# A change to a kernel

A Trainium2 kernel in Tile. Each change is traced through the code before it is run; then its result is given, and at the end why.

## The inputs

From the reference program:

~~~python
kernel_name = 'mk_adj_seq_d4_adj_256_b119c5'
~~~

The reference program's inputs, by name, type and shape:

~~~text
x: float32 [3327, 256]
adj: int32 [3327, 3327]
L0_gnn_Wt: float32 [64, 256]
L0_gnn_bt: float32 [64]
L0_gnn_Wa: float32 [1, 64]
L0_gnn_ba: float32 [1]
L0_gnn_Wp: float32 [256, 64]
L0_gnn_bp: float32 [256]
L0_gnn_gamma: float32 [256]
L0_gnn_beta: float32 [256]
L1_gnn_w_qkv: float32 [256, 768]
L1_gnn_w_proj: float32 [256, 256]
L1_gnn_b_proj: float32 [256]
L1_gnn_w1: float32 [256, 1024]
L1_gnn_b1: float32 [1024]
L1_gnn_w2: float32 [1024, 256]
L1_gnn_b2: float32 [256]
L1_gnn_g1: float32 [256]
L1_gnn_be1: float32 [256]
L1_gnn_g2: float32 [256]
L1_gnn_be2: float32 [256]
L2_gnn_w_qkv: float32 [256, 768]
L2_gnn_w_proj: float32 [256, 256]
L2_gnn_b_proj: float32 [256]
L2_gnn_w1: float32 [256, 1024]
L2_gnn_b1: float32 [1024]
L2_gnn_w2: float32 [1024, 256]
L2_gnn_b2: float32 [256]
L2_gnn_g1: float32 [256]
L2_gnn_be1: float32 [256]
L2_gnn_g2: float32 [256]
L2_gnn_be2: float32 [256]
L3_gnn_w_qkv: float32 [256, 768]
L3_gnn_w_proj: float32 [256, 256]
L3_gnn_b_proj: float32 [256]
L3_gnn_w1: float32 [256, 1024]
L3_gnn_b1: float32 [1024]
L3_gnn_w2: float32 [1024, 256]
L3_gnn_b2: float32 [256]
L3_gnn_g1: float32 [256]
L3_gnn_be1: float32 [256]
L3_gnn_g2: float32 [256]
L3_gnn_be2: float32 [256]
~~~

## The kernel

This version passes the check below. Parts that the changes do not touch are left out, as marked.

~~~python
from contextlib import ExitStack
import concourse.bass as bass
import concourse.tile as tile
from concourse import mybir
from concourse.masks import make_identity
from concourse._compat import with_exitstack
FP = mybir.dt.float32
BF = mybir.dt.bfloat16
I32 = mybir.dt.int32
AF = mybir.ActivationFunctionType
ALU = mybir.AluOpType
AX = mybir.AxisListType
PSUM = bass.MemoryType.PSUM
DRAM = bass.MemoryType.DRAM
P = 128
N = 3327
D = 256
HEADS = 8
HD = D // HEADS
FF = 1024
H0 = 64
LAYERS = (1, 2, 3)
# ... lines 23 to 26 left out
NB = (N + P - 1) // P
# ... lines 28 to 31 left out
TB = 4
U32 = mybir.dt.uint32
CAPS = [40, 24, 22, 21, 20, 20, 19, 19, 18, 18, 17, 17, 17,
# ... lines 35 to 41 left out
GS = 4
NBUF = 10
CB = 4
FAR = 2.0 ** 100
@with_exitstack
def general_path(ctx: ExitStack, tc: tile.TileContext, ins, out: bass.AP):
# ... lines 48 to 51 left out
    ps_tr = ctx.enter_context(tc.tile_pool(name="ps_tr", bufs=2, space=PSUM))
    ps_acc = ctx.enter_context(tc.tile_pool(name="ps_acc", bufs=2, space=PSUM))
    small = ctx.enter_context(tc.tile_pool(name="small", bufs=4))
# ... lines 55 to 77 left out
    with tc.tile_pool(name="l0", bufs=1) as l0, tc.tile_pool(name="l0w", bufs=2) as l0w:
# ... lines 79 to 83 left out
        at = {}
# ... lines 85 to 94 left out
        pt = ps_tr.tile([P, TB, P], FP, tag="tr", name="pt_w")
# ... lines 96 to 100 left out
        def over_partitions(name, n):
            t = l0.tile([P, n], FP, name=f"b_{name}")
            ps = ps_acc.tile([P, D], FP, tag="acc", name=f"pb_{name}")
# ... lines 104 to 112 left out
        for blocks in GROUPS:
# ... lines 114 to 123 left out
            for j, i in enumerate(blocks):
                r = ROWS[i]
                ps = ps_acc.tile([P, D], FP, tag="acc", name=f"ph_{i}")
# ... lines 127 to 147 left out
        for i in range(NB):
# ... lines 149 to 157 left out
            for k0 in range(0, NB, 8):
                ks = list(range(k0, min(k0 + 8, NB)))
                pt = ps_tr.tile([P, 8, P], BF, tag="tr", name=f"ptb_{i}_{k0}")
# ... lines 161 to 204 left out
        for i in range(NB):
            r = ROWS[i]
            pt = ps_tr.tile([P, TB, P], FP, tag="tr", name=f"ptn_{i}")
# ... lines 208 to 210 left out
            ps = ps_acc.tile([P, D], FP, tag="acc", name=f"pp_{i}")
# ... lines 212 to 218 left out
    keep = ctx.enter_context(tc.tile_pool(name="keep", bufs=1))
    wts = ctx.enter_context(tc.tile_pool(name="wts", bufs=1))
# ... lines 221 to 223 left out
    work = ctx.enter_context(tc.tile_pool(name="work", bufs=2))
# ... lines 225 to 227 left out
    def load_weights(L):
# ... lines 229 to 241 left out
        pt = ps_tr.tile([P, TB, P], FP, tag="tr", name=f"ptc_{L}")
# ... lines 243 to 248 left out
    def norm_T(dst, src_ps, gain, shift, n):
        for c in range(2):
            nc.scalar.activation(dst[:, c, :n], src_ps[:, c, :n], AF.Identity,
                                 bias=shift[:, c:c + 1], scale=gain[:, c:c + 1])
    def qkv(L, w, blocks):
# ... lines 254 to 265 left out
        hT = work.tile([P, 2, 512], FP, tag="hT", name=f"hT_{L}_{g}")
# ... lines 267 to 285 left out
    class Block:
# ... lines 287 to 294 left out
        def scores(self, h):
            r, i = self.r, self.i
            p0, c = (h % 4) * HD, h // 4
            S = self.S[h] = scp.tile([P, N], FP, tag="S", name=f"S_{self.id}_{h}")
            part = small.tile([P, len(SCH)], FP, tag="part", name=f"part_{self.id}_{h}")
            for n, (c0, cw) in enumerate(SCH):
                pb = ps_big.tile([P, 2, 512], FP, tag="big", name=f"ps_{self.id}_{h}_{n}")
                pb = pb.rearrange("p a b -> p (a b)")
                for o in range(0, cw, 512):
                    ow = min(512, cw - o)
                    nc.tensor.matmul(pb[:r, o:o + ow], qT[p0:p0 + HD, c, i * P:i * P + r],
                                     kT[p0:p0 + HD, c, c0 + o:c0 + o + ow], start=True, stop=True)
                nc.vector.tensor_tensor_reduce(
                    S[:r, c0:c0 + cw], pb[:r, :cw], self.mask[:r, c0:c0 + cw], 1.0, 2 * DROP,
                    ALU.add, ALU.max, part[:r, n:n + 1])
                if n == len(SCH) - 1:
                    nm = self.nmax[:r, h:h + 1]
                    nc.vector.tensor_reduce(nm, part[:r], AX.X, ALU.max, negate=True)
                    nc.scalar.activation(S[:r], S[:r], AF.Exp, bias=nm,
                                         accum_out=self.den[:r, h:h + 1])
                yield
        def values(self, h):
# ... lines 317 to 325 left out
            before = None
            for n, ks in enumerate(GROUPS):
                pt = ps_tr.tile([P, TB, P], FP, tag="tr", name=f"pt_{self.id}_{h}_{n}")
# ... lines 329 to 333 left out
                for j0, j1, kr in ((0, full, P), (full, len(ks), ROWS[-1])):
                    if j1 > j0:
                        copy = nc.scalar.copy if n % 2 == 0 else nc.vector.tensor_copy
# ... lines 337 to 339 left out
                before = ks, sT
# ... lines 341 to 345 left out
        def project(self):
            r, w = self.r, self.w
            some = small.tile([P, HEADS], FP, tag="some", name=f"some_{self.id}")
# ... lines 349 to 357 left out
            pt = ps_tr.tile([P, TB, P], FP, tag="tr", name=f"pto_{self.id}")
            for c in range(2):
                nc.tensor.transpose(pt[:, c, :r], o[:r, c * P:(c + 1) * P], ident[:r, :r])
            oT = work.tile([P, 2, P], FP, tag="oT", name=f"oT_{self.id}")
            nc.vector.tensor_copy(oT[:, :, :r], pt[:, 0:2, :r])
            ps = ps_acc.tile([P, D], FP, tag="acc", name=f"ppr_{self.id}")
            for c in range(2):
                nc.tensor.matmul(ps[:r], oT[:, c, :r], w["w_proj"][:, c, :],
                                 start=(c == 0), stop=False)
            nc.tensor.matmul(ps[:r], ones[0:1, :r], w["b_proj"], start=False, stop=True)
            xi = x_sb[:r, self.i, :]
            nc.vector.tensor_add(xi, xi, ps[:r])
        def norm(self):
# ... lines 371 to 373 left out
            xn = work.tile([P, D], FP, tag="xn", name=f"xf_{self.id}")
            nc.vector.tensor_scalar(xn, xi, mv[:, 0, 0:1], rs[:, 0:1], ALU.subtract, ALU.mult)
            pt = ps_tr.tile([P, TB, P], FP, tag="tr", name=f"ptf_{self.id}")
            for c in range(2):
                nc.tensor.transpose(pt[:, c, :r], xn[:r, c * P:(c + 1) * P], ident[:r, :r])
            self.fT = work.tile([P, 2, P], FP, tag="fT", name=f"fT_{self.id}")
            norm_T(self.fT, pt, self.w["g2"], self.w["be2"], r)
        def up(self):
            r, w = self.r, self.w
            pb = ps_big.tile([P, 2, 512], FP, tag="big", name=f"pu_{self.id}")
            pb = pb.rearrange("p a (b c) -> p (a b) c", c=P)
            for f in range(FF // P):
                for c in range(2):
                    nc.tensor.matmul(pb[:, f, :r], w["w1"][:, c, f * P:(f + 1) * P],
                                     self.fT[:, c, :r], start=(c == 0), stop=(c == 1))
            self.gT = work.tile([P, FF // P, P], FP, tag="gT", name=f"gT_{self.id}")
            for f in range(FF // P):
                nc.scalar.activation(self.gT[:, f, :r], pb[:, f, :r], AF.Gelu_apprx_tanh,
                                     bias=w["b1"][:, f:f + 1])
        def down(self):
            r, w, i = self.r, self.w, self.i
            ps = ps_acc.tile([P, D], FP, tag="acc", name=f"pd_{self.id}")
            for f in range(FF // P):
                nc.tensor.matmul(ps[:r], self.gT[:, f, :r], w["w2"][:, f, :],
                                 start=(f == 0), stop=False)
            nc.tensor.matmul(ps[:r], ones[0:1, :r], w["b2"], start=False, stop=True)
            xi = x_sb[:r, i, :]
            nc.vector.tensor_add(xi, xi, ps[:r])
            if self.L == LAYERS[-1]:
                nc.sync.dma_start(out[i * P:i * P + r, :], xi)
    for L in LAYERS:
        w = load_weights(L)
        for blocks in GROUPS:
            qkv(L, w, blocks)
        late = []
        before = None
        for i in range(NB):
            b = Block(L, w, i)
            for h in range(HEADS):
                scores = b.scores(h)
                if before is not None:
                    pb, ph = before
                    next(scores)
                    next(scores)
                    for _ in pb.values(ph):
                        next(scores, None)
                    if late:
                        late.pop(0)()
                    if ph == HEADS - 1:
                        late = pb.rest()
                for _ in scores:
                    pass
                before = (b, h)
        b, h = before
        for _ in b.values(h):
# ... lines 429 to 432 left out
def kernel_body(ctx: ExitStack, tc: tile.TileContext, ins, out: bass.AP):
    nc = tc.nc
    keep = ctx.enter_context(tc.tile_pool(name="s_keep", bufs=1))
    dram = ctx.enter_context(tc.tile_pool(name="s_dram", bufs=1, space=DRAM))
    flag = keep.tile([1, 1], I32, name="flag")
# ... lines 438 to 444 left out
def sparse_path(ctx, tc, ins, out, dram, flag):
    nc = tc.nc
    const = ctx.enter_context(tc.tile_pool(name="s_const", bufs=1))
    small = ctx.enter_context(tc.tile_pool(name="s_small", bufs=4))
# ... lines 449 to 459 left out
    kv = {1: dram.tile([PADDED + 1, KVW[1]], FP, name="kv1"),
          2: dram.tile([PADDED, KVW[2]], FP, name="kv2"),
          3: dram.tile([PADDED, KVW[3]], FP, name="kv3")}
    def rsqrt(var, n, name):
        ve, y, u, t = (small.tile([P, 4], FP, tag="rq" + k, name=f"rq{k}_{name}")[:, :n]
                       for k in "vyut")
        nc.vector.tensor_scalar(ve, var, EPS, None, ALU.add)
        nc.vector.tensor_scalar(u.bitcast(I32), ve.bitcast(I32), 1, None, ALU.logical_shift_right)
        nc.vector.tensor_scalar(y.bitcast(I32), u.bitcast(I32), -1.0, float(0x5F1FFFF9),
                                ALU.mult, ALU.add)
        nc.vector.tensor_mul(u, y, y)
        nc.vector.tensor_mul(u, u, ve)
        nc.vector.tensor_scalar(u, u, -0.703952253, 0.703952253 * 2.38924456, ALU.mult, ALU.add)
# ... lines 473 to 475 left out
        nc.vector.scalar_tensor_tensor(t, u, -10.0 / 3.0, u, ALU.add, ALU.mult)
        nc.vector.tensor_scalar(t, t, 0.375, 1.875, ALU.mult, ALU.add)
        nc.vector.tensor_mul(y, y, t)
        return y
    class Norm:
# ... lines 481 to 487 left out
        def scale(self):
            n = self.n
            self.rs = rsqrt(self.mv[:, :n, 1], n, self.name)
            self.nm = small.tile([P, 4], FP, tag="nm", name=f"nm_{self.name}")
            nc.vector.scalar_tensor_tensor(self.nm[:, :n], self.mv[:, :n, 0], -1.0, self.rs,
                                           ALU.mult, ALU.mult)
        def turn(self, j, v, work, pb):
            xn = work.tile([P, D], FP, tag="xn", name=f"xn_{self.name}_{j}")
            nc.scalar.activation(xn, v, AF.Identity, bias=self.nm[:, j:j + 1],
                                 scale=self.rs[:, j:j + 1])
            for c in range(2):
                nc.tensor.transpose(pb[c][:, j * P:(j + 1) * P], xn[:, c * P:(c + 1) * P], ident)
        def out(self, dst, pb, gain, shift):
            n = self.n * P
            for c in range(2):
                nc.scalar.activation(dst[:, c, :n], pb[c][:, :n], AF.Identity,
                                     bias=shift[:, c:c + 1], scale=gain[:, c:c + 1])
    def get(L, name):
        return ins[f"L{L}_gnn_{name}"]
    def gains(L, names, pool, ps, tag):
        cols = pool.tile([16, P], FP, tag="cols", name=f"cols{tag}_{L}")
        o, at = 0, {}
        for name in names:
            n = get(L, name).shape[0] // P
            nc.sync.dma_start(cols[o:o + n, :], get(L, name).rearrange("(c p) -> c p", p=P))
            at[name] = (o, n)
            o += n
        pt = ps(f"ptc{tag}_{L}")
        nc.tensor.transpose(pt[:, :o], cols[:o, :], ident[:o, :o])
        pv = pool.tile([P, 16], FP, tag="pv" + tag, name=f"pv{tag}_{L}")
        nc.scalar.copy(pv[:, :o], pt[:, :o])
        return {k: pv[:, a:a + n] for k, (a, n) in at.items()}
    def load_qkv(L, pool, ps):
        w = pool.tile([P, 2, 3 * D], FP, tag="w_qkv", name=f"s_w_qkv_{L}")
        nc.sync.dma_start(w, get(L, "w_qkv").rearrange("(c p) n -> p c n", p=P))
        return {"w_qkv": w, **gains(L, ("g1", "be1"), pool, ps, "a")}
    with tc.tile_pool(name="a", bufs=1) as a, tc.tile_pool(name="aw", bufs=2) as aw, \
            tc.tile_pool(name="a_tp", bufs=2, space=PSUM) as a_tp, \
            tc.tile_pool(name="a_ps", bufs=3, space=PSUM) as a_ps, \
            tc.tile_pool(name="a_acc", bufs=1, space=PSUM) as a_acc:
        def bank(name):
            return a_ps.tile([P, 512], FP, tag="bank", name=name)
# ... lines 530 to 580 left out
        class Block:
# ... lines 582 to 593 left out
            def turn(self, aT):
                i = self.i
                for k0 in range(0, NB, 7):
                    ks = list(range(k0, min(k0 + 7, NB)))
                    pt = a_tp.tile([P, 8, P], BF, tag="tp", name=f"s_ptb_{i}_{k0}")
                    for m, k in enumerate(ks):
                        nc.tensor.transpose(pt[:, m, :], self.abf[:, k * P:(k + 1) * P], ident_bf)
                    nc.scalar.copy(aT[:, k0:k0 + len(ks), :], pt[:, :len(ks), :])
# ... lines 602 to 609 left out
            def list(self):
                i, cand = self.i, self.cand
                tmp = aw.tile([P, NSEG, 8], FP, tag="ctmp", name=f"ctmp_{i}")
                nc.vector.scalar_tensor_tensor(tmp, cand, 0.0, off, ALU.is_gt, ALU.mult)
                nc.vector.tensor_add(tmp, cand, tmp)
                c2 = tmp.rearrange("p a b -> p (a b)")
                for k in range(0, LMAX, 8):
                    top = lists[:, i, k:k + 8]
                    nc.vector.max(out=top, in_=c2)
                    if k + 8 < LMAX:
                        nc.vector.match_replace(out=c2, in_to_replace=top, in_values=c2,
                                                imm_value=0.0)
        def setup():
            wtT = a.tile([P, 2, H0], FP, name="s_wtT")
            S.wpT = a.tile([H0, D], FP, name="s_wpT")
            pt, pt2 = bank("s_pt_w"), bank("s_pt_w2")
            for c in range(2):
                nc.tensor.transpose(pt[:, c * H0:(c + 1) * H0], wt_raw[:, c * P:(c + 1) * P],
                                    ident[:H0, :H0])
                nc.tensor.transpose(pt2[:H0, c * P:(c + 1) * P], wp_raw[:, c, :], ident)
            nc.vector.tensor_copy(wtT, pt[:, :2 * H0].rearrange("p (c h) -> p c h", c=2))
            nc.vector.tensor_copy(S.wpT, pt2[:H0, :D])
            brow = a.tile([P, nrow], FP, name="s_brow")
            for c0 in range(0, nrow, 512):
                cw = min(512, nrow - c0)
                pb = bank(f"s_pb_row_{c0}")
                nc.tensor.matmul(pb[:, :cw], ones[0:1, :], row[:, c0:c0 + cw],
                                 start=True, stop=True)
                nc.scalar.copy(brow[:, c0:c0 + cw], pb[:, :cw])
# ... lines 639 to 645 left out
            def x_turn(g):
                blocks = GROUPS[g]
                xT = aw.tile([P, 2, 512], FP, tag="hT", name=f"s_xT_{g}")
                for c in range(2):
                    pb = bank(f"s_px_{g}_{c}")
                    for j, i in enumerate(blocks):
                        nc.tensor.transpose(pb[:, j * P:(j + 1) * P],
                                            x_sb[:, i, c * P:(c + 1) * P], ident)
                    (nc.vector.tensor_copy if c else nc.scalar.copy)(
                        xT[:, c, :len(blocks) * P], pb[:, :len(blocks) * P])
                turned[g] = xT
            def h_of(g):
                blocks, xT = GROUPS[g], turned.pop(g)
                ph = bank(f"s_ph_{g}").rearrange("p (b h) -> p b h", h=H0)
                for j, i in enumerate(blocks):
# ... lines 661 to 663 left out
                full = [j for j, i in enumerate(blocks) if ROWS[i] == P]
# ... lines 665 to 686 left out
            ph = bank("s_phsum")
# ... lines 688 to 692 left out
            nc.scalar.copy(S.hsum, ph[:, :H0])
            nc.vector.tensor_mul(rest, h_sb, wa_b[:, None, :].to_broadcast([P, NB, H0]))
            s = S.s = a.tile([P, NB], FP, name="s_s")
            nc.vector.tensor_reduce(s, rest, AX.X, ALU.add)
            nc.vector.tensor_scalar(s, s, ba_b, None, ALU.add)
            nc.vector.scalar_tensor_tensor(s, s, 0.2, s, ALU.mult, ALU.max)
        class Group:
# ... lines 700 to 712 left out
            def steps(self):
                return [self.copy, self.back, self.soft, self.mix, self.project, self.add,
                        self.norm, self.norm1, self.turn1, lambda: self.qkv(0),
                        lambda: self.qkv(2), self.store]
            def copy(self):
                g, w = self.g, self.n * P
                self.sa = aw.tile([P, 512], FP, tag="sa", bufs=1, name=f"s_sa_{g}")
                self.sc = aw.tile([H0 + 1, 512], FP, tag="sc", bufs=1, name=f"s_sc_{g}")
                nc.scalar.copy(self.sa[:, :w], self.pa[:, :w])
                nc.scalar.copy(self.sc[:, :w], self.pc[:H0 + 1, :w])
            def back(self):
                g, n, b0 = self.g, self.n, self.blocks[0]
                pb = bank(f"s_pback_{g}").rearrange("p (b d) -> p b d", d=P)
                for j in range(n):
                    nc.tensor.matmul(pb[:, j, :H0 + 1], self.sc[:, j * P:(j + 1) * P],
                                     ident[:H0 + 1, :H0 + 1], start=True, stop=False)
                    nc.tensor.matmul(pb[:, j, :H0], self.sa[:, j * P:(j + 1) * P], S.fold,
                                     start=False, stop=True)
                self.acc = aw.tile([P, 4, H0 + 1], FP, tag="acc", bufs=1, name=f"s_acc_{g}")
                nc.scalar.copy(self.acc[:, :n, :], pb[:, :n, :H0 + 1])
            def soft(self):
                g, n, b0 = self.g, self.n, self.blocks[0]
# ... lines 735 to 737 left out
                sg = S.s[:, b0:b0 + n]
                dg = deg[:, b0:b0 + n]
# ... lines 740 to 742 left out
                nc.vector.tensor_tensor(OH[:, b0:b0 + n, :],
                                        num[:, None, :nd].to_broadcast([P, n, nd]),
                                        top[:, :, None].to_broadcast([P, n, nd]), ALU.is_equal)
                for j in range(n):
                    i = b0 + j
# ... lines 748 to 751 left out
                    nc.vector.tensor_reduce(rank[:, i:i + 1], t, AX.X, ALU.add)
# ... lines 753 to 756 left out
                nc.vector.tensor_scalar(non, dg, -1.0, float(N), ALU.mult, ALU.add)
                nc.vector.tensor_scalar(ga, dg, 0.0, None, ALU.is_gt)
                nc.vector.tensor_scalar(fa, non, 0.0, None, ALU.is_gt)
                nc.vector.tensor_scalar(tt, ga, -NEG0, NEG0, ALU.mult, ALU.add)
                nc.vector.tensor_mul(m1, sg, ga)
                nc.vector.tensor_add(m1, m1, tt)
                nc.vector.tensor_scalar(tt, fa, -1.0, 1.0, ALU.mult, ALU.add)
                nc.vector.tensor_mul(m0, sg, tt)
                nc.vector.scalar_tensor_tensor(m0, fa, NEG0, m0, ALU.mult, ALU.add)
# ... lines 766 to 771 left out
            def mix(self):
                g, n, b0, acc = self.g, self.n, self.blocks[0], self.acc
                m1, m0, tt = self.m1, self.m0, self.tt
                z = aw.tile([P, 4], FP, tag="s_z", bufs=1, name=f"s_z_{g}")[:, :n]
                nc.vector.tensor_mul(z, deg[:, b0:b0 + n], m1)
# ... lines 777 to 788 left out
            def project(self):
                g, n = self.g, self.n
                pt = bank(f"s_ptn_{g}")
                for j in range(n):
                    nc.tensor.transpose(pt[:H0, j * P:(j + 1) * P], self.nb[:, j, :], ident)
                nT = aw.tile([H0, 512], FP, tag="nT", bufs=1, name=f"s_nT_{g}")
                nc.scalar.copy(nT[:, :n * P], pt[:H0, :n * P])
                self.ps = []
                for j0 in range(0, n, 2):
                    ps = bank(f"s_pp_{g}_{j0}").rearrange("p (b d) -> p b d", d=D)
                    for j in range(2):
                        nc.tensor.matmul(ps[:, j, :], ones[0:1, :], row[:, 2 * D:3 * D],
                                         start=True, stop=False)
                        nc.tensor.matmul(ps[:, j, :], nT[:, (j0 + j) * P:(j0 + j + 1) * P], S.wpT,
                                         start=False, stop=True)
                    self.ps.append(ps)
            def add(self):
                b0 = self.blocks[0]
                self.n0 = Norm(self.n, f"l0_{self.g}")
                for k, ps in enumerate(self.ps):
                    xg = x_sb[:, b0 + 2 * k:b0 + 2 * k + 2, :]
                    nc.vector.tensor_add(xg, xg, ps)
                for j, i in enumerate(self.blocks):
                    self.n0.stats(j, x_sb[:, i, :])
                self.n0.scale()
            def norm(self):
                self.n1 = Norm(self.n, f"q1_{self.g}")
                for j, i in enumerate(self.blocks):
# ... lines 817 to 819 left out
                    nc.vector.scalar_tensor_tensor(xi, xi, self.n0.rs[:, j:j + 1], S.bet_b,
                                                   ALU.mult, ALU.add)
            def norm1(self):
                for j, i in enumerate(self.blocks):
                    self.n1.stats(j, x_sb[:, i, :])
                self.n1.scale()
            def turn1(self):
                g = self.g
                self.hT = aw.tile([P, 2, 512], FP, tag="hT", name=f"s_hT_{g}")
                pb = [bank(f"s_pn_{g}_{c}") for c in range(2)]
                for j, i in enumerate(self.blocks):
                    self.n1.turn(j, x_sb[:, i, :], aw, pb)
                self.n1.out(self.hT, pb, S.w1["g1"], S.w1["be1"])
            def qkv(self, j0):
                if j0 == 0:
                    self.ql = aw.tile([P, 4, D + LMAX], FP, tag="ql", name=f"ql_{self.g}")
                for j in range(j0, min(j0 + 2, self.n)):
                    i = self.blocks[j]
                    pk, pq = bank(f"s_pk_{i}"), bank(f"s_pq_{i}")
                    for ps, c0, c1 in ((pk, D, 3 * D), (pq, 0, D)):
                        for c in range(2):
                            nc.tensor.matmul(ps[:, :c1 - c0], self.hT[:, c, j * P:(j + 1) * P],
                                             S.w1["w_qkv"][:, c, c0:c1],
                                             start=(c == 0), stop=(c == 1))
                    kvr = aw.tile([P, 2 * D], FP, tag="kvr", name=f"s_kvr_{i}")
                    nc.scalar.copy(kvr, pk)
                    nc.scalar.mul(self.ql[:, j, :D], pq[:, :D], -HD ** -0.5)
                    nc.scalar.dma_start(kv[1][1 + i * P:1 + (i + 1) * P, :2 * D], kvr)
            def store(self):
                n, b0 = self.n, self.blocks[0]
                nc.vector.tensor_copy(self.ql[:, :n, D:].bitcast(I32), lists[:, b0:b0 + n, :])
                rows = t1[b0 * P:(b0 + n) * P, :].rearrange("(b p) c -> p b c", p=P)
                nc.scalar.dma_start(rows[:, :, :D], x_sb[:, b0:b0 + n, :])
                nc.scalar.dma_start(rows[:, :, D:], self.ql[:, :n, :])
# ... lines 854 to 859 left out
        def some(n):
            for _ in range(n):
                if late:
                    late.pop(0)()
        def turn(i):
# ... lines 865 to 867 left out
            blk[i].turn(pairs[i // 2][:, :, c0:c0 + P])
        def sums(i):
            groups[i // 4].sums(i % 4 // 2, pairs.pop(i // 2))
            if i % 4 == 3 or i == NB - 1:
                late.extend(groups[i // 4].steps())
        blk[0].load()
        for i in range(NB):
            if i + 1 < NB:
                blk[i + 1].load()
            turn(i)
            if i == 0:
                S.w1 = load_qkv(1, a, bank)
# ... lines 880 to 883 left out
            some(k)
            blk[i].candidates()
            some(k)
            blk[i].list()
            some(k)
        sums(NB - 1)
        some(3)
        before = a.tile([P, nd], FP, name="before")
        nc.vector.tensor_copy(before, places[:, :nd])
# ... lines 893 to 895 left out
        nc.vector.tensor_copy(more[0][:, :nd - 1], before[:, 1:])
# ... lines 897 to 905 left out
        nc.vector.tensor_reduce(r2, t, AX.X, ALU.add)
        nc.vector.tensor_add(rank, rank, r2)
        some(2)
        wide = a.tile([P, NB, KVW[1] - 2 * D], FP, name="wide")
        nc.vector.tensor_copy(wide, rank[:, :, None].to_broadcast(list(wide.shape)))
        nc.scalar.dma_start(kv[1][1:, 2 * D:].rearrange("(b p) c -> p b c", p=P), wide)
        some(1)
        hib = aw.tile([P, NB, NB], BF, tag="abf", bufs=3, name="hib")
        lim = a.tile([P, NB], FP, name="lim")
        nc.vector.tensor_scalar(lim, num[:, :NB], 1.0, float(P), ALU.add, ALU.mult)
# ... lines 916 to 918 left out
        nc.vector.tensor_reduce(hi, hib, AX.X, ALU.add)
        lo = a.tile([P, NB], BF, name="lo")
        nc.vector.scalar_tensor_tensor(lo, hi, -float(P), rank, ALU.mult, ALU.add)
        num_bf = a.tile([P, P], BF, name="num_bf")
        nc.vector.tensor_copy(num_bf, num)
        some(1)
# ... lines 925 to 932 left out
        pp = bank("pp_perm")
# ... lines 934 to 939 left out
        nc.vector.scalar_tensor_tensor(pf[:, :NB], pf[:, :NB], float(P), pf[:, NB:],
                                       ALU.mult, ALU.add)
        nc.vector.tensor_copy(perm, pf[:, :NB])
        some(len(late))
# ... lines 944 to 946 left out
        nc.vector.tensor_reduce(cnt, full, AX.X, ALU.add)
# ... lines 948 to 951 left out
        nc.vector.tensor_reduce(worst[:, 0:1], bad, AX.X, ALU.add)
# ... lines 953 to 955 left out
        while d < nd:
            e = d
            while e < nd and first[e] == first[d]:
                e += 1
            nc.vector.memset(top[:, d:e], float(P * first[d]))
            d = e
        nc.vector.tensor_tensor(worst[0:1, 1:], more[0:1, :], top, ALU.is_gt)
        nc.vector.tensor_scalar(worst[0:1, 1:2], before[0:1, 0:1], 1.0, None, ALU.is_gt)
    big = ctx.enter_context(tc.tile_pool(name="b1", bufs=1))
    wts = ctx.enter_context(tc.tile_pool(name="b_wts", bufs=1))
    ring = ctx.enter_context(tc.tile_pool(name="b_ring", bufs=NBUF))
    work = ctx.enter_context(tc.tile_pool(name="b_work", bufs=2))
# ... lines 968 to 974 stand in the diff
    nc.vector.memset(least, 0.0)
    bp3 = big.tile([96, D], BF, name="bp3")
    nc.vector.memset(bp3, 0.0)
    def bank(name):
        return ps_b.tile([P, 512], FP, tag="b", name=name)
    def load_rest(L):
        w = gains(L, ("g2", "be2", "b1", "b2"), wts, bank, "b")
        for name, c, n in (("w_proj", 2, D), ("w1", 2, FF), ("w2", 8, D)):
            w[name] = wts.tile([P, c, n], FP, tag=name, name=f"s_{name}_{L}")
            nc.sync.dma_start(w[name], get(L, name).rearrange("(c p) n -> p c n", p=P))
        room = work.tile([P, 2 * D], FP, tag="kvr", name=f"s_row_{L}")
        row, part3 = room[:96, :D], room[:96, D:D + D // 2].bitcast(BF)
        nc.vector.memset(row, 0.0)
        for p in (0, 32, 64):
            nc.sync.dma_start(row[p:p + 1, :], get(L, "b_proj")[None, :])
        for p in (0, 32, 64):
            nc.vector.tensor_copy(part3, row)
            nc.vector.tensor_copy(bp3[p:p + 1, :], part3[p:p + 1, :])
            if p < 64:
                nc.vector.tensor_sub(row, row, part3)
        return w
    def gather_rows(b):
# ... lines 997 to 1003 stand in the diff
        CHUNK[b] = ORDER[first:first + CB]
    slots = {b: [(b, s) for s in range(0, CAPS[b], GS)] for b in ORDER}
    class Layer:
        def __init__(self, L, w, nxt):
            self.L, self.w, self.nxt = L, w, nxt
            self.groups = [g for b in ORDER for g in slots[b]]
            self.issued = 0
            self.tiles, self.sc, self.po = {}, {}, {}
            self.rows = 0
            self.short, self.long = [], []
            self.rate = self.credit = 0.0
        def issue(self):
# ... lines 1016 to 1020 left out
            while L == 1 and self.rows < min(NB, ORDER.index(b) + 3):
                gather_rows(ORDER[self.rows])
                self.rows += 1
            n = min(GS, CAPS[b] - s0)
            t = ring.tile([P, GS * KVW[1]], FP, tag="kv", name=f"kv_{L}_{b}_{s0}")
# ... lines 1026 to 1032 left out
        def scores(self, b, s0):
            L, S = self.L, CAPS[b]
            n = min(GS, S - s0)
            t = self.tiles[b, s0]
            if s0 == 0:
                self.sc[b] = work.tile([P, LMAX, HEADS], FP, tag="sc", name=f"sc_{L}_{b}")
                if L == 1:
                    nc.vector.tensor_scalar(pad[:, b, :S],
                                            t2[:, b, 2 * D:2 * D + S].bitcast(I32),
                                            0.0, FAR, ALU.is_equal, ALU.mult)
            k = t[:, :n, :D]
            nc.vector.tensor_mul(k, k, t2[:, b, None, D:2 * D].to_broadcast([P, n, D]))
            nc.vector.tensor_reduce(self.sc[b][:, s0:s0 + n, :],
                                    k.rearrange("p s (h d) -> p s h d", d=HD), AX.X, ALU.add)
            if L == 1:
                nc.scalar.copy(t2[:, b, 2 * D + s0:2 * D + s0 + n].bitcast(I32), t[:, :n, 2 * D])
        def softmax(self, b):
            L, S = self.L, CAPS[b]
            sc = self.sc[b][:, :S, :]
            mx = small.tile([P, 1], FP, tag="mx", name=f"mx_{L}_{b}")
            nc.vector.tensor_tensor_reduce(
                sc, sc, pad[:, b, :S, None].to_broadcast([P, S, HEADS]), 1.0, FAR,
                ALU.add, ALU.min, mx)
            nc.scalar.activation(sc, sc, AF.Exp, bias=mx, scale=-1.0)
        def weights(self, b):
            L, S = self.L, CAPS[b]
            sc = self.sc[b][:, :S, :]
            den = small.tile([P, HEADS], FP, tag="den", name=f"den_{L}_{b}")
            nc.vector.tensor_reduce(den, sc.rearrange("p s h -> p h s"), AX.X, ALU.add)
            nc.vector.reciprocal(den, den)
            nc.vector.tensor_mul(sc, sc, den[:, None, :].to_broadcast([P, S, HEADS]))
            nc.vector.tensor_max(least, least, den)
        def values(self, b, s0):
            L, S = self.L, CAPS[b]
# ... lines 1067 to 1072 stand in the diff
            nc.vector.tensor_mul(
                vw[:, :n * D].rearrange("p (s h d) -> p s h d", h=HEADS, d=HD), v,
                self.sc[b][:, s0:s0 + n, :, None].to_broadcast([P, n, HEADS, HD]))
            for s in range(0, n, 2):
                m = min(2, n - s) * D
                nc.tensor.matmul(self.po[b][:, :m], ident, vw[:, s * D:s * D + m],
                                 start=(s0 + s == 0), stop=(s0 + s + 2 >= S),
                                 skip_group_check=True)
            self.issue()
            if s0 + GS >= S:
                self.short += self.block(b)
        def block(self, b):
            L, w, c = self.L, self.w, {}
            x = t2[:, b, :D]
            chunk = CHUNK[b]
# ... lines 1088 to 1108 stand in the diff
                                     start=False, stop=(k == 1))
            def add():
                nc.vector.tensor_add(x, x, c["ps"][:, :D])
                n2.stats(chunk.index(b), x)
# ... lines 1113 to 1121 stand in the diff
            b0 = blocks[0]
            x = [t2[:, b, :D] for b in blocks]
            js = range(len(blocks))
            c = {}
            def both(*fs):
                return lambda: [f() for f in fs]
            def turns(key, tag):
                def turn(j):
                    if j == 0:
                        c[tag] = [bank(f"p{tag}_{L}_{b0}_{k}") for k in range(2)]
                    c[key].turn(j, x[j], work, c[tag])
                return [both(*(lambda j=j: turn(j) for j in js[k:k + 2])) for k in js[::2]]
            def cols(tag):
                return one.tile([P, 2, CB * P], FP, tag="hT", name=f"{tag}T_{L}_{b0}")
# ... lines 1136 to 1164 stand in the diff
                    nc.scalar.activation(c["yT"][:, e, :n], c["py"][e][:, :n], AF.Identity,
                                         bias=w["b2"][:, e:e + 1])
            def back(j0):
                pb = c["pd", j0] = bank(f"pd_{L}_{b0}_{j0}")
                for j in js[j0:j0 + 2]:
                    for e in range(2):
                        k = (j - j0) * D + e * P
                        nc.tensor.transpose(pb[:, k:k + P], c["yT"][:, e, j * P:(j + 1) * P], ident)
            def add(j):
                k = j % 2 * D
                nc.vector.tensor_add(x[j], x[j], c["pd", j // 2 * 2][:, k:k + D])
                if nxt is not None:
                    if j == 0:
                        c["n1"] = Norm(len(blocks), f"n{L}_{b0}")
                    c["n1"].stats(j, x[j])
            def qkv(j):
                b = blocks[j]
                pk, pq = c["pk", j], c["pq", j] = bank(f"pk_{L}_{b}"), bank(f"pq_{L}_{b}")
                for ps, c0, c1 in ((pk, D, 3 * D), (pq, 0, D)):
                    for e in range(2):
                        nc.tensor.matmul(ps[:, :c1 - c0], c["hT"][:, e, j * P:(j + 1) * P],
                                         nxt["w_qkv"][:, e, c0:c1], start=(e == 0), stop=(e == 1))
            def keep(j):
                b = blocks[j]
                kvr = work.tile([P, 2 * D], FP, tag="kvr", name=f"kvr_{L}_{b}")
                nc.scalar.copy(kvr, c["pk", j])
                nc.scalar.mul(t2[:, b, D:2 * D], c["pq", j][:, :D], -HD ** -0.5)
                nc.scalar.dma_start(kv[L + 1][b * P:(b + 1) * P, :], kvr)
            def store(j):
                b = blocks[j]
                r = ROWS[b]
# ... lines 1196 to 1249 stand in the diff
    for L in LAYERS:
        nxt = load_qkv(L + 1, wts, bank) if L < LAYERS[-1] else None
        Layer(L, w, nxt).run()
        if nxt is not None:
            w = load_rest(L + 1)
    total = const.tile([P, 1], FP, name="total")
    nc.vector.tensor_scalar(least, least, 1e30, None, ALU.is_gt)
    nc.vector.tensor_reduce(total, least, AX.X, ALU.add)
    nc.vector.tensor_add(worst[:, 0:1], worst[:, 0:1], total)
    pw = bank("pw_flag")
    nw = worst.shape[1]
    nc.tensor.matmul(pw[:, :nw], ones, worst, start=True, stop=True)
    nc.vector.tensor_reduce(total[0:1, :], pw[0:1, :nw], AX.X, ALU.add)
# ... lines 1263 to 1265 left out
_LN = ["w_qkv", "w_proj", "b_proj", "w1", "b1", "w2", "b2", "g1", "be1", "g2", "be2"]
# ... lines 1267 to 1284 left out
~~~

## The check

Each version is built for the chip and then run in the instruction-level simulator with its race detector on. The run must end, and the outputs must be finite and agree with the reference within bounds. A version can fail by a data race, a semaphore race, a deadlock, NaN or inf, wrong values, a read of memory that it has not written, or a refusal by the build. The simulator fills memory that was never written with NaN and refuses most reads of bytes that still belong to an earlier tile. Tile gives a tile its slot at its first write; tiles of one tag take their slots in the order in which the code first writes them, while other ready work may be reordered; a deadlock over slots is found when the kernel is built.

## Change 1, to the kernel above

~~~diff
--- before.py
+++ after.py
@@ -968,7 +968,8 @@
     one = ctx.enter_context(tc.tile_pool(name="b_one", bufs=1))
     ps_o = ctx.enter_context(tc.tile_pool(name="b_ps_o", bufs=2, space=PSUM))
     ps_y = ctx.enter_context(tc.tile_pool(name="b_ps_y", bufs=2, space=PSUM))
-    ps_b = ctx.enter_context(tc.tile_pool(name="b_ps_b", bufs=4, space=PSUM))
+    ps_r = ctx.enter_context(tc.tile_pool(name="b_ps_r", bufs=1, space=PSUM))
+    ps_b = ctx.enter_context(tc.tile_pool(name="b_ps_b", bufs=3, space=PSUM))
     t2 = big.tile([P, NB, T1W], FP, name="t2")
     pad = big.tile([P, NB, LMAX], BF, name="pad")
     least = big.tile([P, HEADS], FP, name="least")
@@ -997,7 +998,7 @@
         nc.gpsimd.indirect_dma_start(
             out=t2[:, b, :], out_offset=None, in_=t1,
             in_offset=bass.IndirectOffsetOnAxis(ap=perm[:, b:b + 1].bitcast(U32), axis=0))
-    ORDER = list(range(NB - 1, -1, -1))
+    ORDER = [b for k in range(NB // 2) for b in (NB - 1 - k, k + 1)][:NB - 1] + [0]
     CHUNK = {}
     for k, b in enumerate(ORDER):
         first = k // CB * CB
@@ -1067,6 +1068,8 @@
             n = min(GS, S - s0)
             t = self.tiles.pop((b, s0))
             if s0 == 0:
+                while len(self.po) > 1:
+                    self.short.pop(0)()
                 self.po[b] = ps_o.tile([P, 512], FP, tag="o", name=f"po_{L}_{b}")
             v = t[:, :n, D:2 * D].rearrange("p s (h d) -> p s h d", d=HD)
             vw = work.tile([P, GS * D], FP, tag="vw", bufs=3, name=f"vw_{L}_{b}_{s0}")
@@ -1088,21 +1091,21 @@
             if b == chunk[0]:
                 self.n2 = Norm(len(chunk), f"f{L}_{b}")
             n2 = self.n2
-            po = self.po.pop(b)
             def copy():
                 c["o"] = work.tile([P, 2 * D], FP, tag="o", name=f"o_{L}_{b}")
-                nc.scalar.copy(c["o"], po)
+                nc.scalar.copy(c["o"], self.po.pop(b))
             def turn():
-                pt = bank(f"pto_{L}_{b}")
+                pt = c["pt"] = bank(f"pto_{L}_{b}")
                 for k in range(2):
                     for h in range(2):
                         k0 = h * D + k * P
                         nc.tensor.matmul(pt[:, k * P:(k + 1) * P], c["o"][:, k0:k0 + P], ident,
                                          start=(h == 0), stop=(h == 1))
+            def copy_T():
                 c["oT"] = work.tile([P, 2 * P], FP, tag="oT", name=f"oT_{L}_{b}")
-                nc.scalar.copy(c["oT"], pt[:, :2 * P])
+                nc.scalar.copy(c["oT"], c["pt"][:, :2 * P])
             def project():
-                ps = c["ps"] = bank(f"ppr_{L}_{b}")
+                ps = c["ps"] = ps_r.tile([P, 512], FP, tag="r", name=f"ppr_{L}_{b}")
                 nc.tensor.matmul(ps[:, :D], ones_bf[:96, :], bp3, start=True, stop=False)
                 for k in range(2):
                     nc.tensor.matmul(ps[:, :D], c["oT"][:, k * P:(k + 1) * P], w["w_proj"][:, k, :],
@@ -1113,9 +1116,9 @@
                 if b == chunk[-1]:
                     self.long += self.chunk(chunk, n2)
                     at = ORDER.index(b) + 1
-                    turns = sum(len(slots[i]) + 1 for i in ORDER[at:at + CB])
-                    self.rate = len(self.long) / max(turns, 1)
-            return [copy, turn, project, add]
+                    turns = sum(len(slots[i]) for i in ORDER[at:at + CB])
+                    self.rate = sum(cost for cost, _ in self.long) / max(turns - 2, 1)
+            return [copy, turn, copy_T, project, lambda: None, add]
         def chunk(self, blocks, n2):
             L, w, nxt = self.L, self.w, self.nxt
             n = len(blocks) * P
@@ -1136,29 +1139,24 @@
             def to_hT(key, tag, gain, shift):
                 c["hT"] = cols(tag)
                 c[key].out(c["hT"], c[tag], gain, shift)
-            def up(f0):
-                c["pu"] = [bank(f"pu_{L}_{b0}_{f}") for f in (f0, f0 + 1)]
-                for k in range(2):
-                    f = f0 + k
-                    for e in range(2):
-                        nc.tensor.matmul(c["pu"][k][:, :n], w["w1"][:, e, f * P:(f + 1) * P],
-                                         c["hT"][:, e, :n], start=(e == 0), stop=(e == 1))
-            def gelu(f0):
-                g = c["gT", f0] = work.tile([P, 2, CB * P], FP, tag="gT", name=f"gT_{L}_{b0}_{f0}")
-                for k in range(2):
-                    f = f0 + k
-                    nc.scalar.activation(g[:, k, :n], c["pu"][k][:, :n], AF.Gelu_apprx_tanh,
-                                         bias=w["b1"][:, f:f + 1])
-            def down(f0):
-                if f0 == 0:
+            def up(f):
+                c["pu", f] = bank(f"pu_{L}_{b0}_{f}")
+                for e in range(2):
+                    nc.tensor.matmul(c["pu", f][:, :n], w["w1"][:, e, f * P:(f + 1) * P],
+                                     c["hT"][:, e, :n], start=(e == 0), stop=(e == 1))
+            def gelu(f):
+                g = c["gT", f] = work.tile([P, CB * P], FP, tag="gT", bufs=4,
+                                           name=f"gT_{L}_{b0}_{f}")
+                nc.scalar.activation(g[:, :n], c.pop(("pu", f))[:, :n], AF.Gelu_apprx_tanh,
+                                     bias=w["b1"][:, f:f + 1])
+            def down(f):
+                if f == 0:
                     c["py"] = [ps_y.tile([P, 512], FP, tag="y", name=f"py_{L}_{b0}_{k}")
                                for k in range(2)]
-                g = c.pop(("gT", f0))
-                for k in range(2):
-                    for e in range(2):
-                        f = f0 + k
-                        nc.tensor.matmul(c["py"][e][:, :n], w["w2"][:, f, e * P:(e + 1) * P],
-                                         g[:, k, :n], start=(f == 0), stop=(f == FF // P - 1))
+                g = c.pop(("gT", f))
+                for e in range(2):
+                    nc.tensor.matmul(c["py"][e][:, :n], w["w2"][:, f, e * P:(e + 1) * P],
+                                     g[:, :n], start=(f == 0), stop=(f == FF // P - 1))
             def shift():
                 c["yT"] = cols("y")
                 for e in range(2):
@@ -1196,54 +1194,73 @@
                 nc.gpsimd.indirect_dma_start(
                     out=out, in_=t2[:r, b, :D], in_offset=None,
                     out_offset=bass.IndirectOffsetOnAxis(ap=perm[:r, b:b + 1].bitcast(U32), axis=0))
+            def at(cost, *fs):
+                return (cost, lambda: [f() for f in fs])
             c["n2"] = n2
-            steps = [n2.scale, *turns("n2", "f"), lambda: to_hT("n2", "f", w["g2"], w["be2"]),
-                     lambda: up(0), both(lambda: gelu(0), lambda: up(2)),
-                     both(lambda: gelu(2), lambda: down(0)), lambda: up(4),
-                     both(lambda: gelu(4), lambda: down(2)), lambda: up(6),
-                     both(lambda: gelu(6), lambda: down(4)), lambda: down(6), shift, lambda: back(0)]
+            k = n / 512
+            steps = [at(2, n2.scale), *(at(2, t) for t in turns("n2", "f")),
+                     at(2, lambda: to_hT("n2", "f", w["g2"], w["be2"]))]
+            F = FF // P
+            for f in range(F + 3):
+                fs = []
+                if 0 <= f - 2 < F:
+                    fs.append(lambda f=f: gelu(f - 2))
+                if 0 <= f - 3 < F:
+                    steps.append(at(2 * k, *fs, lambda f=f: down(f - 3)))
+                    fs = []
+                if f < F or fs:
+                    steps.append(at(2 * k, *fs, *([lambda f=f: up(f)] if f < F else [])))
+            steps += [at(1.5, shift), at(1.5, lambda: back(0))]
             if len(blocks) > 2:
-                steps.append(lambda: back(2))
-            steps += [lambda j=j: add(j) for j in js]
+                steps.append(at(1.5, lambda: back(2)))
+            steps += [at(1, lambda j=j: add(j)) for j in js]
             if nxt is not None:
-                steps += [lambda: c["n1"].scale(), *turns("n1", "n"),
-                          lambda: to_hT("n1", "n", nxt["g1"], nxt["be1"]), lambda: qkv(0)]
+                steps += [at(2, lambda: c["n1"].scale()), *(at(2, t) for t in turns("n1", "n")),
+                          at(2, lambda: to_hT("n1", "n", nxt["g1"], nxt["be1"])),
+                          at(3, lambda: qkv(0))]
                 for j in js:
-                    after = [lambda j=j: keep(j)]
+                    fs = [lambda j=j: keep(j)]
                     if j + 1 < len(blocks):
-                        after.append(lambda j=j: qkv(j + 1))
-                    steps.append(both(*after))
+                        fs.append(lambda j=j: qkv(j + 1))
+                    steps.append(at(3, *fs))
             else:
-                for j in js:
-                    steps += [lambda j=j: store(j)]
+                steps += [at(1, lambda j=j: store(j)) for j in js]
             return steps
         def some(self):
-            if self.short:
-                self.short.pop(0)()
-            self.credit = min(self.credit + self.rate, 4.0)
-            while self.credit >= 1.0:
-                self.credit -= 1.0
-                if self.long:
-                    self.long.pop(0)()
+            for _ in range(2 if len(self.short) > 6 else 1):
+                if self.short:
+                    self.short.pop(0)()
+            self.credit = min(self.credit + self.rate, 8.0)
+            while self.long and self.credit > 0:
+                cost, step = self.long.pop(0)
+                self.credit -= cost
+                step()
         def run(self):
             for _ in range(NBUF):
                 self.issue()
-            before = []
-            for b in ORDER + [None]:
-                now = slots[b] if b is not None else []
-                for k in range(max(len(now), len(before))):
-                    if k < len(now):
-                        self.scores(*now[k])
-                    if k == 0 and before:
-                        self.weights(before[0][0])
-                    if k < len(before):
-                        self.values(*before[k])
+            todo, wait = [], {}
+            def value():
+                if todo[0][1] == 0:
+                    self.weights(todo[0][0])
+                self.values(*todo.pop(0))
+            for k, b in enumerate(ORDER):
+                while k > 1 and todo and todo[0][0] == ORDER[k - 2]:
+                    value()
+                for g in slots[b]:
+                    self.scores(*g)
+                    for i in wait:
+                        wait[i] += 1
+                    for _ in range(2 if len(todo) > NBUF // 2 else 1):
+                        if todo and wait[todo[0][0]] > 1:
+                            value()
                     self.some()
-                if b is not None:
-                    self.softmax(b)
-                    self.some()
-                before = now
-            self.rate = 1.0
+                self.softmax(b)
+                todo += slots[b]
+                wait[b] = 0
+            while todo:
+                value()
+                self.some()
+            self.rate = 4.0
             while self.short or self.long:
                 self.some()
     w = load_rest(1)
~~~

### Trace

1. The hunks in order.
 - PSUM pools: `ps_b` goes from 4 to 3 bufs, and a new `ps_r` has 1.
 - `ORDER` becomes interleaved.
 - `values` drains `self.short` while `len(self.po) > 1`.
 - `block`: `copy` pops `po` late, `turn` is split by `copy_T`, `project` writes a `ps_r` tile, and one empty step is added.
 - `rate` becomes a cost sum.
 - `up/gelu/down` work per `f`, and `gT` becomes four [P, 512] tiles.
 - `steps` becomes (cost, function) pairs, and `some` spends credit.
 - `run` uses a `todo` list with a `wait` count.

2. Space. PSUM: 2 + 2 + 1 + 3 = 8 tiles of [P, 512] fp32, each 2 KiB. The Trainium skill's PSUM page gives 8 banks of 2 KiB per partition, so the fit is exact, as 2 + 2 + 4 was. `gT` was 2 x 4 KiB and is now 4 x 2 KiB, with no growth.

3. `ORDER`. N = 3327 gives NB = 26. The comprehension yields 25, 1, 24, 2, ..., 14, 12, 13, 13, and `[:NB - 1]` drops the second 13. With `[0]` appended there are 26 distinct blocks. Chunks of CB = 4 give six full ones and a last chunk [13, 0]. Does any chunk code need neighbouring block numbers? `x = [t2[:, b, :D] for b in blocks]`, `keep` and `store` index by `blocks[j]`, so none does. `gather_rows` advances to `ORDER.index(b) + 3`, which is past b itself, so the row of b is gathered before its slots use it.

4. Ring of 10. Can `scores` ask for `self.tiles[b, s0]` before it is issued? Ten issues come first, then one per `values`, so a new group needs at most 9 scored and unvalued groups before it. Only finished blocks enter `todo`.
 - First trip: block 25 has at most 5 groups (CAPS falls to 17 by index 10), so at most 5 are outstanding.
 - k = 1, block 1, CAPS 24, 6 groups: the first score adds one; from the second `wait` is 2 and each score is followed by a value, so the count stays near 6.
 - k = 2: at most 6 remain from block 1; g1 makes 7, g2 makes 8, then `len(todo)` of 6 gives two values.
 - Last: block 0 has 40/4 = 10 groups. Block 12 is drained at its start and block 13 leaves at most 5. g2 to g6 value those five; then block 0's own groups build up, with 9 outstanding before g10, which is the tenth.
 That fits exactly. `todo` pops in the order of `self.groups`, so ring slots free in issue order.

5. The `sc` tag. Its pool `work` has bufs=2. Before scoring block k, `while k > 1 and todo and todo[0][0] == ORDER[k - 2]: value()` emits every reader of the tile two back. Earlier ones went before, as `todo` is FIFO. `weights` runs at s0 == 0, after that block's `softmax`, since `todo += slots[b]` follows it.

6. `po`, two banks. Could `self.short.pop(0)` meet an empty list? If two entries are in `self.po`, both blocks have had their last `values`, so `self.short += self.block(b)` has queued both copies. An entry leaves only inside `copy`, so the loop reaches the copy that shortens the dict. The block in progress is never popped, because its steps are queued only when `s0 + GS >= S`. The copy of the older block is emitted before the first matmul of a third tile.

7. `ps_r`, one bank. Short steps are one FIFO, `[copy, turn, copy_T, project, lambda: None, add]` per block. A second `project` comes after the first block's `add`, which reads `c["ps"]`. At most one tile is live in code order. The forced drain of step 6 pops from the same front and keeps the order.

8. `ps_b`, three banks. How many tiles can be live when a fourth is written?
 - Short work: `pto` lives from `turn` to `copy_T`, with no other bank use, so 1.
 - Long, norms: `turns` takes 2 and `to_hT` reads both.
 - Long, MLP: up(0), up(1); at f = 2 `gelu(0)` precedes `up(2)`; at f = 3 `gelu(1), down(0)` is a step before `up(3)`. Thus 2.
 - `back(0)`, `back(2)`: 2, read by the adds, which all precede the n1 turns.
 - `qkv`: pk and pq are 2; `keep(j)` precedes `qkv(j + 1)` inside one step.
 The two lists sum to 3 at any interleaving, because `self.long` is itself FIFO across chunks. Weight loads run between `run()` calls or before them, when both lists are empty. In code order every reader precedes the write that needs its slot, so no wait cycle forms.

9. MLP indices. F = 8 and f runs 0 to 10. f = 8: gelu(6), down(5). f = 9: gelu(7), down(6). f = 10: down(7) alone. Each f is upped, activated and accumulated once, with start at 0 and stop at 7. `gT` holds at most two live tiles of 4. Lambdas bind `f=f`; `at` captures its own `fs`. Inside `py`, the two `e` tiles are separate banks, so a `start` clears only its own. The next chunk's `down(0)` follows the earlier `shift`. In tag "hT" of `one`, fT, yT and nT follow each other, each read before the next is written.

10. Norm tiles. `small` has 4 bufs per tag. `n2` of the next chunk can overlap `n2` or `n1` of the present one; that makes two. `rate` spreads a chunk's cost over the next four blocks' groups less two, and credit may go negative by one step, so the backlog stays about one chunk. The lines of `Norm.__init__` are left out, so its exact tags cannot be counted.

11. Termination and types. Every entry of `steps` is made by `at`, so `cost, step = self.long.pop(0)` unpacks. The final `while self.short or self.long` gains positive rate each pass; for the last chunk `max(turns - 2, 1)` is 1, and credit is capped at 8. The end loop values all of `todo`. Layer L + 1 starts after both lists are empty, so every `keep` write of kv precedes its gathers in code.

12. Engines. `copy_T` and `copy` are ScalarE reads of PSUM, `add` is VectorE with one PSUM input, and the matmuls write PSUM in fp32. The PSUM page of the Trainium skill allows each, including at most one PSUM tensor for VectorE.

13. Weighing. No fault was found. The riskiest access is a third bank of `ps_b` beside two long-lived ones, closed by `ps_r` taking `ppr` out and by `copy_T` preceding `project`. Next is the tenth ring tile of block 0, closed by its being the last block with exactly ten groups. The forecast is that the version passes; the remainder of doubt is the unseen Norm tags.

Verdict before the run: it passes the check (chance of passing: 88 in 100).

### Result

The version passed the check.

## Why change 1 passed

A near version deadlocked:

~~~text
DeadlockException: Deadlock detected!
Tile s_w_proj_2_9186 (needed by I-9187, InstDMACopy from kernel.py::985) is waiting for a slot of tag 'w_proj' of pool 'b_wts' (bufs=1); all of that tag's slots are held by s_w_proj_1_4643.
Tile sc_1_2_4975 (needed by I-4978, InstTensorReduce from kernel.py::1046) is waiting for a slot of tag 'sc' of pool 'b_work' (bufs=2); all of that tag's slots are held by sc_1_1_4824, sc_1_24_4913.
[cut]
~~~

From that version to this one:

~~~diff
--- before.py
+++ after.py
@@ -1069,4 +1069,6 @@
             t = self.tiles.pop((b, s0))
             if s0 == 0:
+                while len(self.po) > 1:
+                    self.short.pop(0)()
                 self.po[b] = ps_o.tile([P, 512], FP, tag="o", name=f"po_{L}_{b}")
             v = t[:, :n, D:2 * D].rearrange("p s (h d) -> p s h d", d=HD)
@@ -1090,8 +1092,7 @@
                 self.n2 = Norm(len(chunk), f"f{L}_{b}")
             n2 = self.n2
-            po = self.po.pop(b)
             def copy():
                 c["o"] = work.tile([P, 2 * D], FP, tag="o", name=f"o_{L}_{b}")
-                nc.scalar.copy(c["o"], po)
+                nc.scalar.copy(c["o"], self.po.pop(b))
             def turn():
                 pt = c["pt"] = bank(f"pto_{L}_{b}")
@@ -1239,26 +1240,24 @@
                 self.issue()
             todo, wait = [], {}
-            for b in ORDER:
-                for k, g in enumerate(slots[b]):
+            def value():
+                if todo[0][1] == 0:
+                    self.weights(todo[0][0])
+                self.values(*todo.pop(0))
+            for k, b in enumerate(ORDER):
+                while k > 1 and todo and todo[0][0] == ORDER[k - 2]:
+                    value()
+                for g in slots[b]:
                     self.scores(*g)
                     for i in wait:
                         wait[i] += 1
-                    n = 0
-                    while todo and wait[todo[0][0]] >= 2 and n < 2:
-                        i = todo[0][0]
-                        if todo[0][1] == 0:
-                            self.weights(i)
-                        self.values(*todo.pop(0))
-                        n += 1
-                        if not len(todo) > NBUF - 4:
-                            break
+                    for _ in range(2 if len(todo) > NBUF // 2 else 1):
+                        if todo and wait[todo[0][0]] > 1:
+                            value()
                     self.some()
                 self.softmax(b)
                 todo += slots[b]
                 wait[b] = 0
-            for g in todo:
-                if g[1] == 0:
-                    self.weights(g[0])
-                self.values(*g)
+            while todo:
+                value()
                 self.some()
             self.rate = 4.0
~~~

The easiest place to break is tag `sc`: pool `work` has `bufs=2`, and `scores` writes a new tile at `s0 == 0`. The rule, from the check's text, is that tiles of one tag are first written in code order. Since `tc.manual_schedule` fixes each engine's order in this kernel, the code must finish the last reads of the tile two blocks back before scoring a third block.

`ORDER` starts 25, 1, 24, 2. The near version's message names exactly this: `sc_1_2_4975` waits while `sc_1_1_4824` and `sc_1_24_4913` hold both slots.

In its loop over blocks, that version valued only after a score, and took a second value only if `len(todo) > NBUF - 4`, that is, above 6. Block 1 has CAPS 24, so six groups. If block 24 has five groups (its CAPS entry is left out), only g2 to g5 value: four of six. At least two are still ahead in code when block 2 is scored, so block 1's tile is not free. The blocked `s_w_proj_2` is likely downstream, since `load_rest(2)` follows layer 1.

The passing version has `while k > 1 and todo and todo[0][0] == ORDER[k - 2]: value()` before the scores. With the same five groups, its new cadence values 2 + 1 + 1 + 1 = 5, so this line still emits one leftover. As `todo` is FIFO, no older block remains either. The chip was not run.

The trace in hindsight. The forecast was right. Step 5 decided it: it quoted the drain on `ORDER[k - 2]` and tied it to the two `sc` slots, the very tag the near version's message names. Step 13 ranked `ps_b` and the ring above it, although step 5 had closed the place that broke in the near version.



Step 4's five-group bounds rest on CAPS entries past the printed thirteen, and step 10 rests on the left-out `Norm` lines and on an estimate that the backlog stays about one chunk. The pass settles both for this build and simulator run only.

To carry over. When a change reorders blocks of unequal length or delays their readers, check for each tag with few slots that the last read of the tile being displaced stands in the code before the first write of the new one, counting groups for a long block followed by a short one.
